# A change to a kernel

A Trainium2 kernel in raw Bass. Each change is traced through the code before it is run; then its result is given, and at the end why.

## The inputs

From the reference program:

~~~python
kernel_name = 'mk_macaron_d1_jaxref_r4_1d1b89'
~~~

The reference program's inputs, by name, type and shape:

~~~text
L0_attn_x: float32 [4, 1024, 256]
L0_attn_Wq: float32 [256, 256]
L0_attn_Wk: float32 [256, 256]
L0_attn_Wv: float32 [256, 256]
L0_attn_Wa: float32 [256, 512]
L0_attn_Wg: float32 [256, 256]
L0_attn_Wo: float32 [256, 256]
L0_attn_ln1_scale: float32 [256]
L0_attn_ln1_bias: float32 [256]
L0_attn_W1: float32 [256, 1024]
L0_attn_b1: float32 [1024]
L0_attn_W2: float32 [1024, 256]
L0_attn_b2: float32 [256]
L0_attn_ln2_scale: float32 [256]
L0_attn_ln2_bias: float32 [256]
L0_ffn_gate_w: float32 [256, 8]
L0_ffn_gate_b: float32 [8]
L0_ffn_w1: float32 [8, 256, 1024]
L0_ffn_b1: float32 [8, 1024]
L0_ffn_w2: float32 [8, 1024, 256]
L0_ffn_b2: float32 [8, 256]
~~~

## The kernel

This version passes the check below. Parts that the changes do not touch are left out, as marked.

~~~python
from contextlib import ExitStack
import concourse.bass as bass
from concourse import mybir
F32 = mybir.dt.float32
F32R = mybir.dt.float32r
BF16 = mybir.dt.bfloat16
I32 = mybir.dt.int32
ALU = mybir.AluOpType
ACT = mybir.ActivationFunctionType
AX = mybir.AxisListType.X
P = 128
BATCH, SEQ, D, F = 4, 1024, 256, 1024
N = BATCH * SEQ
NE, CAP = 8, 160
SLOTS = NE * CAP
KD, KF = D // P, F // P
NT = N // P
BT = 512
JT = BT // P
NB = N // BT
ST = SLOTS // P
GE = 4
NG = NE // GE
GT = GE * CAP // P
GS = GE * CAP
QT = 2
QW = QT * P
RE, IM, KK, VV, GG, QQ = range(6)
NPR = 6
WE = KD * F + KF * D
TWO_PI = 6.2831845
HALF_PI = 1.5707963
ROUND = 12582912.0
TINY = 1e-30
LN_EPS, LN_EPS_IN = 1e-6, 1e-5
BIG = 8192.0
class Chain:
    def __init__(self, eng, sem):
        self.eng, self.sem, self.base, self.n = eng, sem, 0, 0
    def step(self, ins):
        ins.then_inc(self.sem, 1)
        self.n += 1
        return self.n
    def after(self, n=None):
        n = self.n if n is None else n
        self.eng.wait_ge(self.sem, self.base + n)
    def link(self, ins):
        self.step(ins)
        self.after()
class Block:
    def __init__(self, i, c):
        self.i, self.c = i, c
        self.n = i * 2 + c
        self.par = c % 2
        self.turn = i + c // 2
    def plus(self, k):
        return Block(self.i, self.c + k)
class Semaphores:
    def __init__(self, nc):
        self.nc, self.all = nc, []
    def new(self, name):
        self.all.append(self.nc.alloc_semaphore(name=name))
        return self.all[-1]
    def __enter__(self):
        return self
    def __exit__(self, *_):
        self.nc.all_engine_barrier()
        self.nc.clear_and_free_semaphores(self.all)
        self.nc.all_engine_barrier()
def norm_rows(nc, out, x, mean, rstd):
    return nc.vector.tensor_scalar(out, x, mean, rstd, ALU.subtract, ALU.mult)
def macaron_kernel(nc, x, wq, wk, wv, wa, wg, wo, ln1_s, ln1_b, w1, b1, w2, b2, ln2_s, ln2_b,
                   gate_w, gate_b, ew1, eb1, ew2, eb2, out):
    x_mid = nc.dram_tensor("x_mid", [N, D], F32, kind="Internal").ap()
    z_mid = nc.dram_tensor("z_mid", [N, D], F32, kind="Internal").ap()
# ... lines 76 to 78 left out
    with ctx:
        def sb(name, shape, dt, c=ctx):
            return c.enter_context(nc.sbuf_tensor(name, shape, dt))
# ... lines 82 to 84 left out
            before=sb("before", [P, P], F32),
# ... lines 86 to 107 left out
        bank = [ctx.enter_context(nc.psum_tensor(f"bank{k}", [P, 512], F32)) for k in range(8)]
# ... lines 109 to 113 left out
def expert_half_step(nc, turn, src, dst, copy_from, bank, cst, ring0, gate_w, gate_b, ew1, eb1, ew2, eb2,
                     dense, dense_src):
    first = turn == 0
    with ExitStack() as ctx:
        sems = ctx.enter_context(Semaphores(nc))
        def sb(name, shape, dt):
            return ctx.enter_context(nc.sbuf_tensor(f"{name}_{turn}", shape, dt))
        def sem(name):
            return sems.new(f"{name}_{turn}")
# ... lines 123 to 134 left out
        run = sb("run", [P, NE, NT], F32)
# ... lines 136 to 140 left out
        gate = sb("gate", [P, ST], F32)
# ... lines 142 to 148 left out
        spare = sb("spare_v", [P, 1], F32)
# ... lines 150 to 179 left out
        def w1_of(s):
            return ring[s][:, 0:KD * F].rearrange("p (k f) -> p k f", k=KD)
        def w2_of(s):
            return ring[s][:, KD * F:WE].rearrange("p (m d) -> p m d", m=KF)
# ... lines 184 to 201 left out
        def raw_view(n):
            shape = pieces[n][1].shape
            return xc[n % 2][:].rearrange("p a b -> p (a b)")[:, 0:shape[1] * shape[2]].rearrange(
                "p (k n) -> p k n", k=shape[1])
        @block.sync
        def _(sp):
            if first:
                sp.dma_start(cst["gate_w"][:], gate_w.rearrange("(k p) e -> p k e", p=P)).then_inc(gp_in, 16)
                sp.dma_start(cst["gate_b"][:], gate_b.partition_broadcast(P)).then_inc(gp_in, 16)
                sp.dma_start(cst["eb"][:], eb1.rearrange("e (m p) -> (e m) p", p=P)).then_inc(gp_in, 16)
                sp.dma_start(cst["eb2r"][:], eb2.rearrange("e (m p) -> (e m) p", p=P)).then_inc(gp_in, 16)
                for k in range(2):
                    sp.dma_start(xc[k][:], src[k * BT:(k + 1) * BT, :].rearrange("(j p) d -> p j d", p=P)).then_inc(x_in[k], 16)
                with sp.Fori(1, NB // 2) as i:
                    for k in range(2):
                        rows = src[bass.ds(i * (2 * BT) + k * BT, BT), :].rearrange("(j p) d -> p j d", p=P)
                        sp.wait_ge(tp_ready, i * (2 * KD) + (k - 1) * KD)
                        sp.dma_start(xc[k][:], rows).then_inc(x_in[k], 16)
                sp.dma_start(dst, copy_from).then_inc(copied, 16)
            for e in range(NE):
                s = e % GE
                if e >= GE:
                    sp.wait_ge(down_ready, KD * (e - GE + 1))
                sp.dma_start(w1_of(s), ew1[e].rearrange("(k p) f -> p k f", p=P)).then_inc(w_in[s], 16)
                sp.dma_start(w2_of(s), ew2[e].rearrange("(m p) d -> p m d", p=P)).then_inc(w_in[s], 16)
                if first and e == GE - 1:
                    sp.wait_ge(xt_ready, NB * KD)
                    for n, (piece, _, _) in enumerate(pieces):
                        if n >= 2:
                            sp.wait_ge(raw_done, n - 1)
                        sp.dma_start(raw_view(n), piece).then_inc(raw_in[n % 2], 16)
        @block.gpsimd
        def _(pool):
            own = Chain(pool, gps)
            if first:
                def put(t, pattern, base=0, rows=0):
                    own.step(nc.gpsimd.iota(t, pattern=pattern, base=base, channel_multiplier=rows,
                                            allow_small_or_imprecise_dtypes=True))
                own.step(nc.gpsimd.memset(cst["ident"][:], 0.0))
                own.step(nc.gpsimd.memset(cst["before"][:], 1.0))
                own.step(nc.gpsimd.memset(cst["ones"][:], 1.0))
                own.step(nc.gpsimd.memset(cst["not_first"][:], 1.0))
                own.step(nc.gpsimd.memset(cst["eps_in"][:], LN_EPS_IN))
                own.step(nc.gpsimd.memset(cst["eps_ln"][:], LN_EPS))
                own.step(nc.gpsimd.memset(cst["minus_half"][:], -0.5))
                put(cst["iota_p"][:], [[1, P]])
                put(cst["desc"][:], [[-1, NE]], base=NE)
                put(cst["first_slot"][:], [[CAP, NE]])
                put(cst["tile_no"][:], [[1, ST]])
                put(cst["tok_t"][:], [[1, NT]], base=1)
                put(cst["tok_p"][:], [[0, 1]], rows=1)
                own.after()
                own.step(nc.gpsimd.affine_select(out=cst["ident"][:], in_=cst["ident"][:], compare_op=ALU.not_equal,
                                                 fill=1.0, base=0, pattern=[[-1, P]], channel_multiplier=1))
                own.step(nc.gpsimd.affine_select(out=cst["before"][:], in_=cst["before"][:], compare_op=ALU.is_gt,
                                                 fill=0.0, base=0, pattern=[[1, P]], channel_multiplier=-1))
                own.step(nc.gpsimd.memset(cst["not_first"][:, :, 0:1], 0.0))
                own.after()
                nc.gpsimd.memset(rs[:], 0.0).then_inc(made, 1)
                own.base, own.n = own.n, 0
                start = own.base
                with pool.Fori(0, NB) as i:
                    pool.wait_ge(var_ready, i + 1)
                    nc.gpsimd.tensor_tensor(rs[:, 0:JT], mv[:, 0:JT, 1], cst["eps_in"][:, 0:JT],
                                            ALU.add).then_inc(gps, 1)
                    pool.wait_ge(gps, i + (start + 1))
                    nc.gpsimd.tensor_tensor(rs[:, 0:JT], rs[:, 0:JT], cst["minus_half"][:, 0:JT],
                                            ALU.pow).then_inc(rstd_ready, 1)
                own.base, own.n = start + NB, 0
            pool.wait_ge(idx_ready, 1)
            for a in range(ST):
                nc.gpsimd.indirect_dma_start(
                    out=xg[:, a, :], out_offset=None, in_=src,
                    in_offset=bass.IndirectOffsetOnAxis(ap=idx_g[:, a:a + 1], axis=0)).then_inc(xg_in[a], 16)
            pool.wait_ge(gvar_ready, 1)
            own.link(nc.gpsimd.tensor_tensor(rs[:], mv[:, :, 1], cst["eps_in"][:], ALU.add))
            nc.gpsimd.tensor_tensor(rs[:], rs[:], cst["minus_half"][:], ALU.pow).then_inc(grstd_ready, 1)
            for n, (_, hi, lo) in enumerate(pieces):
                pool.wait_ge(raw_in[n % 2], 16 * (n // 2 + 1))
                nc.gpsimd.tensor_copy(hi, raw_view(n)).then_inc(raw_hi, 1)
                pool.wait_ge(raw_hi, n + 1)
                nc.gpsimd.tensor_tensor(lo, raw_view(n), hi.bitcast(F32), ALU.subtract).then_inc(raw_done, 1)
            if first:
                pool.wait_ge(copied, 16)
            for g in range(NG):
                for r in range(GT):
                    pool.wait_ge(xo_ready, g * GT + (r + 1))
                    nc.gpsimd.indirect_dma_start(
                        out=dst, out_offset=bass.IndirectOffsetOnAxis(ap=idx_grp[:, r:r + 1], axis=0),
                        in_=xo[:, r, :], in_offset=None, bounds_check=N - 1,
                        oob_is_err=False).then_inc(scattered, 16)
            pool.wait_ge(scattered, 16 * ST)
        @block.vector
        def _(v):
            own = Chain(v, dve)
            V = nc.vector
            if first:
# ... lines 299 to 301 left out
                own.step(V.tensor_copy(cst["b1t"][:], bank[4][:, 0:NE * KF]))
                V.tensor_copy(cst["b2t"][:], bank[4][:, NE * KF:NE * (KF + KD)]).then_inc(bt_done, 1)
                own.base, own.n = own.n, 0
                start, per = own.base, 2 * JT - 1
                with v.Fori(0, NB // 2) as i:
                    own.base = i * (2 * per) + start
                    for k in range(2):
# ... lines 309 to 327 left out
                        V.tensor_tensor(cst["logits"][:, bass.ds(i * (2 * JT) + k * JT, JT), :], lg, gb,
                                        ALU.add).then_inc(lg_done, 1)
                own.base, own.n = start + NB * per, 0
                v.wait_ge(lg_done, NB)
            lg = cst["logits"][:]
            def wide(t):
                return t[:].unsqueeze(2).to_broadcast([P, NT, NE])
            def small(c):
                return cst[c][:].unsqueeze(1).to_broadcast([P, NT, NE])
            top, total, prob, best, kept, slot, tile_f, row_f = r1
            own.link(V.reduce_max(top[:], lg, AX))
            V.tensor_tensor(r8[0][:], lg, wide(top), ALU.subtract).then_inc(shifted, 1)
            v.wait_ge(shifted, 1)
            own.link(V.tensor_scalar(r8[1][:], r8[0][:], 0.0, None, ALU.is_equal))
# ... lines 342 to 408 left out
            with v.Fori(0, NG) as g:
# ... lines 410 to 415 left out
                for r in range(GT):
                    v.wait_ge(otp_ready, g * GT + (r + 1))
                    V.scalar_tensor_tensor(xo[:, r, :], bank[6 + r % 2][:, 0:D], gate_grp[:, r:r + 1],
                                           xg[:, bass.ds(g * GT + r, 1), :].rearrange("p a d -> p (a d)"),
                                           ALU.mult, ALU.add).then_inc(xo_ready, 1)
                v.wait_ge(eo_done, g * (KD * GE) + KD * GE)
                v.wait_ge(scattered, g * (16 * GT) + 16 * GT)
        @block.scalar
        def _(act):
            S = nc.scalar
            if first:
                with act.Fori(0, NB) as i:
                    for k in range(KD):
                        act.wait_ge(tp_ready, KD * i + (k + 1))
                        S.activation(xt[:, k, :], bank[k][:], ACT.Copy).then_inc(xt_ready, 1)
            act.wait_ge(shifted, 1)
            S.activation(r8[2][:], r8[0][:], ACT.Exp).then_inc(exped, 1)
            for a in range(ST):
                act.wait_ge(gtp_ready, a + 1)
                S.activation(xdt[:, :, a * P:(a + 1) * P],
                             bank[a % 2][:, 0:KD * P].rearrange("p (k n) -> p k n", k=KD),
                             ACT.Copy).then_inc(xdt_ready, 1)
            with act.Fori(0, NG) as g:
                act.wait_ge(grp_ready, g + 1)
                def gelus(s):
                    for m in range(KF):
                        b = m % 4
                        act.wait_ge(up_ready[b], g * (2 * GE) + (2 * s + m // 4 + 1))
                        S.activation(hid[:, s % 2, m, :], bank[b][:, 0:CAP], ACT.Gelu_apprx_tanh,
                                     bias=b1_grp[:, s * KF + m:s * KF + m + 1]).then_inc(gelu_done[b], 1)
                def biases(s):
                    for d in range(KD):
                        act.wait_ge(down_ready, g * (GE * KD) + (s * KD + d + 1))
                        S.activation(eot[:, d, s * CAP:(s + 1) * CAP], bank[4 + d][:, 0:CAP], ACT.Identity,
                                     bias=b2_grp[:, s * KD + d:s * KD + d + 1]).then_inc(eo_done, 1)
                gelus(0)
                for s in range(1, GE):
                    gelus(s)
                    biases(s - 1)
                biases(GE - 1)
        @block.tensor
        def _(pe):
            T = nc.tensor
# ... lines 459 to 496 left out
            with pe.Fori(0, NG) as g:
                def up(s):
                    pe.wait_ge(w_in[s], g * 32 + 32)
                    for m in range(KF):
                        b = m % 4
                        if s or m >= 4:
                            pe.wait_ge(gelu_done[b], g * (2 * GE) + (2 * s + m // 4))
                        for k in range(KD):
                            ins = T.matmul(bank[b][:, 0:CAP], w1_of(s)[:, k, m * P:(m + 1) * P],
                                           xdt[:, k, bass.ds(g * GS + s * CAP, CAP)],
                                           start=k == 0, stop=k == KD - 1)
                        ins.then_inc(up_ready[b], 1)
                def down(s):
                    for b in range(4):
                        pe.wait_ge(gelu_done[b], g * (2 * GE) + (2 * s + 2))
                    for d in range(KD):
                        if s:
                            pe.wait_ge(eo_done, g * (GE * KD) + s * KD)
                        for m in range(KF):
                            ins = T.matmul(bank[4 + d][:, 0:CAP], w2_of(s)[:, m, d * P:(d + 1) * P],
                                           hid[:, s % 2, m, :], start=m == 0, stop=m == KF - 1)
                        ins.then_inc(down_ready, 1)
# ... lines 519 to 532 left out
def attention(nc, x_mid, z_mid, outf, bank, cst, dense, b1, b2, ln1_s, ln1_b, ln2_s, ln2_b):
    with ExitStack() as ctx:
        sems = ctx.enter_context(Semaphores(nc))
        def sb(name, shape, dt=F32):
            return ctx.enter_context(nc.sbuf_tensor(name, shape, dt))
        def sem(name):
            return sems.new(name)
# ... lines 540 to 547 left out
        ta, tb, tg, tc, td = (sb(f"t_{k}", [P, KD, BT]) for k in "abgcd")
# ... lines 549 to 565 left out
        tiny, quarter = sb("tiny", [P, 1]), sb("quarter", [P, 1])
        spare, spare_v = sb("spare", [P, 1]), sb("spare_w", [P, 1])
# ... lines 568 to 575 left out
        dve, actc, gps = sem("dve_own"), sem("act_own"), sem("gps_own")
# ... lines 577 to 587 left out
        turns, phi, rounded, frac, trig = sem("turns"), sem("phi"), sem("rounded"), sem("frac"), sem("trig")
        half_ready, ygf, ygh, yg_done = sem("half_ready"), sem("ygf"), sem("ygh"), sem("yg_done")
        wo_ready, o_attn_read = sem("wo_ready"), sem("o_attn_read")
        var = [sem(f"var{k}") for k in range(3)]
        rstd = [sem(f"rstd{k}") for k in range(3)]
        n_ready, nt_ready, yf_ready, yt_ready = sem("n_ready"), sem("nt_ready"), sem("yf_ready"), sem("yt_ready")
        up_ready = [sem(f"upq_ready{k}") for k in range(2)]
        gelu_done = [sem(f"geluq_done{k}") for k in range(2)]
        h_split, down_ready, o_ffn_read = sem("h_split"), sem("downq_ready"), sem("o_ffn_read")
        xb_ready, x_ready, x3_ready = sem("xb_ready"), sem("x_ready"), sem("x3_ready")
        x3t_ready, x3t_done, lgq_ready, lgq_done = sem("x3t_ready"), sem("x3t_done"), sem("lgq_ready"), sem("lgq_done")
        def wait(eng, s, value):
            if not isinstance(value, int) or value > 0:
                eng.wait_ge(s, value)
        def steps(b, n):
            def at(k, name, j=0):
                if n is None or 0 <= n + k < NB:
                    yield name, b.plus(k), j
            yield from at(-1, "load_quarter", 0)
            yield from at(-1, "wo", 0)
            yield from at(+1, "z_stats")
            yield from at(0, "square")
            yield from at(-2, "out_stats", 1)
            yield from at(-1, "load_quarter", 1)
            yield from at(-1, "mix_stats", 0)
            yield from at(0, "project", 4)
            yield from at(+1, "z_norm")
            yield from at(-2, "out_norm", 1)
            yield from at(-1, "mix_norm", 0)
            yield from at(0, "project", 5)
            yield from at(+1, "z_turn")
            yield from at(-1, "mix_turn", 0)
            yield from at(0, "root")
            yield from at(-2, "next_norm", 1)
            yield from at(-1, "mix_split", 0)
            yield from at(+1, "z_low")
            yield from at(0, "denominator")
            yield from at(-1, "up", 0)
            yield from at(0, "tangent", 0)
            yield from at(-1, "wo", 1)
            yield from at(-1, "up", 1)
            yield from at(0, "gate_half")
            yield from at(-2, "next_turn", 1)
            yield from at(0, "tangent", 1)
            yield from at(-1, "mix_stats", 1)
            yield from at(0, "gate")
            yield from at(-1, "up", 2)
            yield from at(+1, "project", 0)
            yield from at(-1, "up", 3)
            yield from at(-2, "logits", 1)
            yield from at(+2, "load_z")
            yield from at(0, "phase")
            yield from at(-1, "mix_norm", 1)
            yield from at(+1, "project", 1)
            yield from at(-1, "mix_turn", 1)
            yield from at(-1, "down", 0)
            yield from at(0, "turns")
            yield from at(0, "turned_back")
            yield from at(-1, "mix_split", 1)
            yield from at(-1, "out_stats", 0)
            yield from at(+1, "project", 2)
            yield from at(0, "scan", 0)
            yield from at(-1, "out_norm", 0)
            yield from at(-1, "up", 4)
            yield from at(0, "scan", 1)
            yield from at(-1, "up", 5)
            yield from at(-1, "next_norm", 0)
            yield from at(+1, "project", 3)
            yield from at(-1, "next_turn", 0)
            yield from at(0, "rotate")
            yield from at(-1, "up", 6)
            yield from at(-1, "up", 7)
            yield from at(0, "gated", 0)
            yield from at(-1, "logits", 0)
            yield from at(-1, "down", 1)
            yield from at(0, "gated", 1)
        def run(eng, do, own, per):
            def go(b, n):
                for name, at, j in steps(b, n):
                    if name in do:
                        do[name](at, j)
            for n in range(-2, 2):
                go(Block(0, n), n)
            first = own.base + own.n - per
            with eng.Fori(1, NB // 2 - 1) as i:
                own.base, own.n = i * per + first, 0
                for k in range(2):
                    go(Block(i, k), None)
                assert own.n == per, own.n
            own.base, own.n = first + (NB // 2 - 1) * per, 0
            for n in range(NB - 2, NB + 2):
                go(Block(0, n), n)
        block = ctx.enter_context(nc.Block())
        @block.sync
        def _(sp):
            sp.dma_start(ln1s_t[:], ln1_s.rearrange("(k p) -> p k", p=P),
                         allow_slow_non_contiguous=True).then_inc(par_in, 16)
            sp.dma_start(ln1b_t[:], ln1_b.rearrange("(k p) -> p k", p=P),
                         allow_slow_non_contiguous=True).then_inc(par_in, 16)
            sp.dma_start(b1_t[:], b1.rearrange("(k p) -> p k", p=P),
                         allow_slow_non_contiguous=True).then_inc(par_in, 16)
            sp.dma_start(ln2s_b[:], ln2_s.partition_broadcast(P)).then_inc(par_in, 16)
            sp.dma_start(ln2b_b[:], ln2_b.partition_broadcast(P)).then_inc(par_in, 16)
            sp.dma_start(b2_raw[0:1, :], b2.partition_broadcast(1)).then_inc(par_in, 16)
            sp.dma_start(b2_raw[32:33, :], b2.partition_broadcast(1)).then_inc(par_in, 16)
            def load_z(b, j):
                rows = x_mid[bass.ds(b.n * BT, BT), :].rearrange("(j p) d -> p j d", p=P)
                if b.c > 1 or not isinstance(b.i, int):
                    sp.wait_ge(zh_ready, (b.n - 1) * KD)
                    sp.wait_ge(z_stored[b.par], b.turn * 16)
                sp.dma_start(zb[b.par][:], rows).then_inc(z_in[b.par], 16)
            def load_quarter(b, q):
                r = bass.ds(b.n * BT + q * QW, QW)
                zrows = z_mid[r, :].rearrange("(j p) d -> p j d", p=P)
                xrows = x_mid[r, :].rearrange("(j p) d -> p j d", p=P)
                wait(sp, z_stored[b.par], b.turn * 16 + 16)
                wait(sp, x_ready, 2 * b.n - 1 + q)
                sp.dma_start(zr[q][:], zrows).then_inc(zr_in[q], 16)
                sp.dma_start(xr[q][:], xrows).then_inc(xr_in[q], 16)
            run(sp, dict(load_z=load_z, load_quarter=load_quarter), Chain(sp, gps), 0)
        @block.gpsimd
        def _(pool):
            G = nc.gpsimd
            own = Chain(pool, gps)
            own.step(G.memset(tiny[:], TINY))
            own.step(G.memset(quarter[:], HALF_PI))
            own.step(G.memset(spare[:], 0.5))
            own.step(G.memset(b2_hl[:].bitcast(F32), 0.0))
            own.step(G.memset(ones_r[:].bitcast(F32), 1.0))
            own.after()
            G.memset(rsz[:], 0.0).then_inc(par_ready, 1)
            def power(rs, mv, eps, n, done):
                own.link(G.tensor_tensor(rs[:], mv[:, :, 1], cst[eps][:, 0:n], ALU.add))
                G.tensor_tensor(rs[:], rs[:], cst["minus_half"][:, 0:n], ALU.pow).then_inc(done, 1)
            def z_stats(b, j):
                pool.wait_ge(zvar, b.n + 1)
                power(rsz, mvz, "eps_in", JT, zrstd)
            def z_norm(b, j):
                rows = z_mid[bass.ds(b.n * BT, BT), :].rearrange("(j p) d -> p j d", p=P)
                pool.wait_ge(z_ready, b.n + 1)
                pool.dma_start(rows, zb[b.par][:]).then_inc(z_stored[b.par], 16)
            def mix_stats(b, q):
                pool.wait_ge(var[0], 2 * b.n + (q + 1))
                power(rsq[0], mvq[0], "eps_ln", QT, rstd[0])
            def mix_norm(b, q):
                pool.wait_ge(xr_in[q], b.n * 16 + 16)
                G.tensor_tensor(xr[q][:], xr[q][:], ln2b_b[:].unsqueeze(1).to_broadcast([P, QT, D]),
                                ALU.add).then_inc(xb_ready, 1)
            def out_stats(b, q):
                pool.wait_ge(var[1], 2 * b.n + (q + 1))
                power(rsq[1], mvq[1], "eps_ln", QT, rstd[1])
            def out_norm(b, q):
                rows = outf[bass.ds(b.n * BT + q * QW, QW), :].rearrange("(j p) d -> p j d", p=P)
                pool.wait_ge(x_ready, 2 * b.n + (q + 1))
                pool.dma_start(rows, xo[:]).then_inc(o_stored, 16)
                pool.wait_ge(var[2], 2 * b.n + (q + 1))
                power(rsq[2], mvq[2], "eps_in", QT, rstd[2])
            pool.wait_ge(par_in, 16 * 7)
            run(pool, dict(z_stats=z_stats, z_norm=z_norm, mix_stats=mix_stats, mix_norm=mix_norm,
                           out_stats=out_stats, out_norm=out_norm), own, 2 * (1 + 2 * (1 + 2)))
            pool.wait_ge(o_stored, 16 * 2 * NB)
            for k in range(2):
                pool.wait_ge(z_stored[k], 16 * NB // 2)
        @block.vector
        def _(v):
            V = nc.vector
# ... lines 754 to 759 left out
            def stats(src, st, mv, n, done):
                for t in range(n):
                    own.step(V.bn_stats(st[:, t, :], src(t)))
                own.after()
                V.memset(spare_v[:], 0.0)
                for t in range(n):
                    ins = V.bn_aggr(mv[:, t, :], st[:, t, :])
                    if t < n - 1:
                        own.step(ins)
                ins.then_inc(done, 1)
            def z_stats(b, j):
                v.wait_ge(z_in[b.par], b.turn * 16 + 16)
                stats(lambda t: zb[b.par][:, t, :], stz, mvz, JT, zvar)
            def z_norm(b, j):
                z = zb[b.par]
                v.wait_ge(zvar, b.n + 1)
                v.wait_ge(zrstd, b.n + 1)
                for t in range(JT):
                    ins = norm_rows(nc, z[:, t, :], z[:, t, :], mvz[:, t, 0:1], rsz[:, t:t + 1])
                    if t < JT - 1:
                        own.step(ins)
                ins.then_inc(z_ready, 1)
            def z_low(b, j):
                for k in range(KD):
                    v.wait_ge(zh_ready, b.n * KD + (k + 1))
                    V.tensor_tensor(zt_l[:, k, :], proj[k][:], zt_h[:, k, :].bitcast(F32),
                                    ALU.subtract).then_inc(proj_read[k], 1)
            def project(b, j):
                h, i = divmod(j, 3)
                k, g = kv[b.par][:, h, :], qg[b.par][:, h, :]
# ... lines 790 to 795 left out
                if i == 2:
                    v.wait_ge(g_tanh, b.n * 2 + (h + 1))
                    V.scalar_tensor_tensor(g, g, 1.0, proj[0][:], ALU.add, ALU.mult).then_inc(proj_read[0], 1)
                    v.wait_ge(proj_read[0], use + (at + 3))
                    v.wait_ge(proj_ready[1], use + (at + 3))
                    V.tensor_tensor(g, g, proj[1][:], ALU.mult).then_inc(proj_read[1], 1)
            def square(b, j):
                for h in range(KD):
                    v.wait_ge(squares, b.n * 2 + (h + 1))
                    V.tensor_tensor(ta[:, h, :], ta[:, h, :], tb[:, h, :], ALU.add).then_inc(m2_ready, 1)
                    own.step(V.tensor_scalar(tg[:, h, :], re[:, h, :], 0.0, 0.5, ALU.is_ge, ALU.subtract))
            def denominator(b, j):
                own.after()
                for h in range(KD):
                    v.wait_ge(rho, b.n * 2 + (h + 1))
                    V.tensor_tensor(tg[:, h, :], tg[:, h, :], ta[:, h, :], ALU.mult).then_inc(signed, 1)
                for h in range(KD):
                    v.wait_ge(signed, b.n * 2 + (h + 1))
                    V.scalar_tensor_tensor(tc[:, h, :], tg[:, h, :], 2.0, re[:, h, :], ALU.mult,
                                           ALU.add).then_inc(den_done, 1)
            def tangent(b, h):
                v.wait_ge(den_done, b.n * 2 + (h + 1))
                own.link(V.reciprocal(tc[:, h, :], tc[:, h, :]))
                V.tensor_tensor(ta[:, h, :], im[:, h, :], tc[:, h, :], ALU.mult).then_inc(t_done, 1)
            def phase(b, j):
                own.after()
                for h in range(KD):
                    first = 0.0 if b.par == 0 else carry[:, h, 0:1]
                    v.wait_ge(turns, b.n * 2 + (h + 1))
                    V.tensor_tensor_scan(tb[:, h, :], ta[:, h, :], ta[:, h, :], first, ALU.add,
                                         ALU.add).then_inc(phi, 1)
            def whole(b, j):
                for h in range(KD):
                    v.wait_ge(rounded, b.n * 2 + (h + 1))
                    V.scalar_tensor_tensor(ta[:, h, :], tc[:, h, :], ROUND, tb[:, h, :], ALU.subtract,
                                           ALU.subtract, reverse1=True).then_inc(frac, 1)
            hs = range(KD)
            def gate(b, j):
                v.wait_ge(den_done, b.n * 2 + KD)
                for h in hs:
                    v.wait_ge(half_ready, b.n * 2 + (h + 1))
                    own.step(V.scalar_tensor_tensor(tg[:, h, :], tg[:, h, :], 0.0, tb[:, h, :], ALU.is_ge, ALU.add))
            def turned_back(b, j):
                k = kv[b.par]
                v.wait_ge(frac, b.n * 2 + KD)
                if b.par == 0:
                    own.link(V.tensor_copy(carry[:, :, 0:1], ta[:, :, BT - 1:BT]))
                for h in hs:
                    v.wait_ge(trig, b.n * 2 + (h + 1))
                    own.step(V.tensor_tensor(ta[:, h, :], td[:, h, :], k[:, h, :], ALU.mult))
                for h in hs:
                    own.step(V.tensor_tensor(tb[:, h, :], tc[:, h, :], k[:, h, :], ALU.mult))
            def scan(b, part):
                k = kv[b.par]
                out, src = (k, ta) if part == 0 else (ta, tb)
                own.after()
                for h in hs:
                    first = 0.0 if b.par == 0 else carry[:, h, 1 + part:2 + part]
                    own.step(V.tensor_tensor_scan(out[:, h, :], tg[:, h, :], src[:, h, :], first, ALU.mult, ALU.add))
            def rotate(b, j):
                k = kv[b.par]
                own.after()
                if b.par == 0:
                    own.step(V.tensor_copy(carry[:, :, 1:2], k[:, :, BT - 1:BT]))
                    own.step(V.tensor_copy(carry[:, :, 2:3], ta[:, :, BT - 1:BT]))
                    own.after()
                for h in hs:
                    own.step(V.tensor_tensor(k[:, h, :], k[:, h, :], td[:, h, :], ALU.mult))
                for h in hs:
                    own.step(V.tensor_tensor(ta[:, h, :], ta[:, h, :], tc[:, h, :], ALU.mult))
            def gated(b, part):
# ... lines 867 to 875 left out
                else:
                    for h in hs:
                        v.wait_ge(ygh, b.n * 2 + (h + 1))
                        V.tensor_tensor(yg_l[:, h, :], ta[:, h, :], yg_h[:, h, :].bitcast(F32),
                                        ALU.subtract).then_inc(yg_done, 1)
            def mix_stats(b, q):
                quarter_no = b.n * 2 + q
                v.wait_ge(wo_ready, quarter_no + 1)
                v.wait_ge(zr_in[q], b.n * 16 + 16)
                wait(v, nt_ready, quarter_no)
                V.tensor_tensor(vn[:], o_attn[:].rearrange("p (t d) -> p t d", t=QT), zr[q][:],
                                ALU.add).then_inc(o_attn_read, 1)
                v.wait_ge(o_attn_read, quarter_no + 1)
                stats(lambda t: vn[:, t, :], stq[0], mvq[0], QT, var[0])
            def mix_norm(b, q):
                quarter_no = b.n * 2 + q
                v.wait_ge(var[0], quarter_no + 1)
                v.wait_ge(rstd[0], quarter_no + 1)
                for t in range(QT):
                    ins = norm_rows(nc, vn[:, t, :], vn[:, t, :], mvq[0][:, t, 0:1], rsq[0][:, t:t + 1])
                    if t < QT - 1:
                        own.step(ins)
                ins.then_inc(n_ready, 1)
            def mix_split(b, q):
                quarter_no = b.n * 2 + q
                v.wait_ge(yf_ready, quarter_no + 1)
                wait(v, down_ready, quarter_no)
                V.tensor_tensor(yt_l[:], yf[:], yt_h[q][:].bitcast(F32), ALU.subtract).then_inc(yt_ready, 1)
            def up(b, j):
                q, m = divmod(j, KF // 2)
                v.wait_ge(gelu_done[m % 2], b.n * 4 + (2 * q + m // 2 + 1))
                pair = slice(2 * m, 2 * m + 2)
                V.tensor_tensor(ht_l[:, pair, :], hf[m % 2][:], ht_h[:, pair, :].bitcast(F32),
                                ALU.subtract).then_inc(h_split, 1)
            def out_stats(b, q):
                quarter_no = b.n * 2 + q
                o = o_ffn[:].rearrange("p (t d) -> p t d", t=QT)
# ... lines 913 to 921 left out
                ins.then_inc(o_ffn_read, 1)
            def out_norm(b, q):
                quarter_no = b.n * 2 + q
                v.wait_ge(o_ffn_read, quarter_no + 1)
# ... lines 926 to 935 left out
            def next_norm(b, q):
                quarter_no = b.n * 2 + q
                v.wait_ge(var[2], quarter_no + 1)
                v.wait_ge(rstd[2], quarter_no + 1)
                wait(v, x3t_ready, quarter_no)
                for t in range(QT):
                    ins = norm_rows(nc, x3[:, t, :], xo[:, t, :], mvq[2][:, t, 0:1], rsq[2][:, t:t + 1])
                    if t < QT - 1:
                        own.step(ins)
                ins.then_inc(x3_ready, 1)
            def logits(b, q):
                v.wait_ge(lgq_ready, b.n * 2 + (q + 1))
                V.tensor_tensor(cst["logits"][:, bass.ds(b.n * JT + q * QT, QT), :],
                                turn_x[:, 0:QT * NE].rearrange("p (t e) -> p t e", e=NE),
                                cst["gate_b"][:].unsqueeze(1).to_broadcast([P, QT, NE]), ALU.add).then_inc(lgq_done, 1)
            per_block = (2 * JT - 1) + (JT - 1) + 10 * KD
            per_quarter = (2 * QT - 1) + (QT - 1) + (3 * QT - 2) + (3 * QT - 2) + (QT - 1)
# ... lines 953 to 958 left out
        def _(act):
            S = nc.scalar
            own = Chain(act, actc)
            act.wait_ge(par_in, 16 * 7)
            act.wait_ge(par_ready, 1)
            def z_turn(b, j):
                for k in range(KD):
                    act.wait_ge(proj_ready[k], b.n * 7 + 1)
                    S.activation(zt_h[:, k, :], proj[k][:], ACT.Copy).then_inc(zh_ready, 1)
            def project(b, j):
                h, i = divmod(j, 3)
                k, g = kv[b.par][:, h, :], qg[b.par][:, h, :]
# ... lines 971 to 973 left out
                if i == 0:
                    if later:
                        wait(act, den_done, b.n * 2 + (h - 1))
                    S.activation(re[:, h, :], proj[0][:], ACT.Copy).then_inc(proj_read[0], 1)
                    act.wait_ge(proj_ready[1], at)
                    if later:
                        wait(act, t_done, b.n * 2 + (h - 1))
                    S.activation(im[:, h, :], proj[1][:], ACT.Copy).then_inc(proj_read[1], 1)
                if i == 1:
                    if b.c > 1 or not isinstance(b.i, int):
                        wait(act, yg_done, b.n * 2 + (h - 3))
                    S.activation(k, proj[0][:], ACT.Copy).then_inc(proj_read[0], 1)
                if i == 2:
                    S.activation(g, proj[0][:], ACT.Tanh, scale=0.5).then_inc(g_tanh, 1)
            def square(b, j):
                act.wait_ge(proj_read[0], b.n * 7 + 5)
                act.wait_ge(proj_read[1], b.n * 7 + 5)
                for h in range(KD):
                    if b.c > 0 or not isinstance(b.i, int):
                        wait(act, yg_done, b.n * 2 + (h - 1))
                    own.step(S.activation(ta[:, h, :], re[:, h, :], ACT.Square))
                    S.activation(tb[:, h, :], im[:, h, :], ACT.Square).then_inc(squares, 1)
            def root(b, j):
                for h in range(KD):
                    act.wait_ge(m2_ready, b.n * 2 + (h + 1))
                    S.activation(ta[:, h, :], ta[:, h, :], ACT.Sqrt, bias=tiny[:, 0:1]).then_inc(rho, 1)
            def phase(b, j):
                own.step(S.activation(spare[:], tiny[:], ACT.Sin))
                for h in range(KD):
                    act.wait_ge(t_done, b.n * 2 + (h + 1))
                    own.step(S.activation(ta[:, h, :], ta[:, h, :], ACT.Arctan))
                for h in range(KD):
                    own.after(own.n - 1 + h)
                    S.activation(ta[:, h, :], ta[:, h, :], ACT.Copy, scale=0.15915494309189535).then_inc(turns, 1)
            def whole(b, j):
                for h in range(KD):
                    act.wait_ge(phi, b.n * 2 + (h + 1))
                    S.activation(tc[:, h, :], tb[:, h, :], ACT.Copy, bias=ROUND).then_inc(rounded, 1)
                for h in range(KD):
                    act.wait_ge(frac, b.n * 2 + (h + 1))
                    own.step(S.activation(tb[:, h, :], ta[:, h, :], ACT.Abs))
                    own.step(S.activation(tc[:, h, :], ta[:, h, :], ACT.Sin, scale=TWO_PI))
                    own.after(own.n - 1)
                    S.activation(td[:, h, :], tb[:, h, :], ACT.Sin, scale=-TWO_PI, bias=quarter[:, 0:1]).then_inc(trig, 1)
            def gate_half(b, j):
                for h in range(KD):
                    act.wait_ge(signed, b.n * 2 + (h + 1))
                    own.step(S.activation(tb[:, h, :], tg[:, h, :], ACT.Tanh))
                for h in range(KD):
                    own.after(own.n - 1 + h)
                    S.activation(tb[:, h, :], tb[:, h, :], ACT.Copy, scale=0.5, bias=-0.5).then_inc(half_ready, 1)
            def gated(b, part):
                if part == 1:
                    return
                for h in range(KD):
                    act.wait_ge(ygf, b.n * 2 + (h + 1))
                    wait(act, wo_ready, b.n * 2)
                    S.activation(yg_h[:, h, :], ta[:, h, :], ACT.Copy).then_inc(ygh, 1)
            def mix_turn(b, q):
                quarter_no = b.n * 2 + q
                act.wait_ge(nt_ready, quarter_no + 1)
                wait(act, yt_ready, quarter_no)
                wait(act, down_ready, quarter_no - 1)
                for out in (yf, yt_h[q]):
                    for k in range(KD):
                        ins = S.activation(out[:, k, :], turn_n[:, k * QW:(k + 1) * QW], ACT.Identity,
                                           scale=ln1s_t[:, k:k + 1], bias=ln1b_t[:, k:k + 1])
                        if out is yf or k < KD - 1:
                            own.step(ins)
                ins.then_inc(yf_ready, 1)
            def up(b, j):
                q, m = divmod(j, KF // 2)
                act.wait_ge(up_ready[m % 2], b.n * 4 + (2 * q + m // 2 + 1))
                wait(act, h_split, b.n * 8 + (4 * q + (m - 1 if m > 1 else 0)))
                for t in range(2):
                    ins = S.activation(hf[m % 2][:, t, :], upb[m % 2][:, t * QW:(t + 1) * QW],
                                       ACT.Gelu_apprx_tanh, bias=b1_t[:, 2 * m + t:2 * m + t + 1])
                    own.step(ins)
                own.after()
                S.activation(ht_h[:, 2 * m:2 * m + 2, :], hf[m % 2][:], ACT.Copy).then_inc(gelu_done[m % 2], 1)
            def next_turn(b, q):
                quarter_no = b.n * 2 + q
                act.wait_ge(x3t_ready, quarter_no + 1)
                wait(act, lgq_ready, quarter_no)
                S.activation(x3t[:].rearrange("p k n -> p (k n)"), turn_x[:], ACT.Copy).then_inc(x3t_done, 1)
            run(act, dict(z_turn=z_turn, project=project, square=square, root=root, phase=phase, turns=whole,
                          gate_half=gate_half, gated=gated, mix_turn=mix_turn, up=up, next_turn=next_turn), own,
                2 * (2 + 7 + 2 + 2 * (3 + KF)))
        @block.tensor
        def _(pe):
            T = nc.tensor
            pe.wait_ge(par_ready, 1)
            def split_matmul(out, left, right, start, stop):
                T.matmul(out, left[0], right[0], start=start, stop=False)
                T.matmul(out, left[0], right[1], start=False, stop=False)
                return T.matmul(out, left[1], right[0], start=False, stop=stop)
            def z_turn(b, j):
                pe.wait_ge(z_ready, b.n + 1)
                for k in range(KD):
                    wait(pe, proj_read[k], b.n * 7)
                    for t in range(JT):
                        ins = T.transpose(proj[k][:, t * P:(t + 1) * P], zb[b.par][:, t, k * P:(k + 1) * P], ident[:])
                    ins.then_inc(proj_ready[k], 1)
            def project(b, j):
                h, i = divmod(j, 3)
                if i == 0:
                    pe.wait_ge(proj_read[1], b.n * 7 + (1 + 3 * h))
                for n in range(2):
                    wait(pe, proj_read[n], b.n * 7 + (1 + 3 * h + i))
                    c = slice((2 * i + n) * D + h * P, (2 * i + n) * D + (h + 1) * P)
                    for k in range(KD):
                        ins = split_matmul(proj[n][:], (w_in_h[:, k, c], w_in_l[:, k, c]),
                                           (zt_h[:, k, :], zt_l[:, k, :]), k == 0, k == KD - 1)
                    ins.then_inc(proj_ready[n], 1)
            def wo(b, q):
                quarter_no = b.n * 2 + q
                pe.wait_ge(yg_done, b.n * 2 + 2)
                wait(pe, o_attn_read, quarter_no)
                for t in range(QT):
                    c = slice((q * QT + t) * P, (q * QT + t + 1) * P)
                    for k in range(KD):
                        ins = split_matmul(o_attn[:, t * D:(t + 1) * D], (yg_h[:, k, c], yg_l[:, k, c]),
                                           (wo_h[:, k, :], wo_l[:, k, :]), k == 0, k == KD - 1)
                ins.then_inc(wo_ready, 1)
            def mix_turn(b, q):
                quarter_no = b.n * 2 + q
                pe.wait_ge(n_ready, quarter_no + 1)
                wait(pe, yf_ready, quarter_no)
                for k in range(KD):
                    for t in range(QT):
                        ins = T.transpose(turn_n[:, k * QW + t * P:k * QW + (t + 1) * P], vn[:, t, k * P:(k + 1) * P],
                                          ident[:])
                ins.then_inc(nt_ready, 1)
            def up(b, j):
                q, m = divmod(j, KF // 2)
                if m == 0:
                    pe.wait_ge(yt_ready, b.n * 2 + (q + 1))
                wait(pe, gelu_done[m % 2], b.n * 4 + (2 * q + m // 2))
                for t in range(2):
                    c = slice((2 * m + t) * P, (2 * m + t + 1) * P)
                    for k in range(KD):
                        ins = split_matmul(upb[m % 2][:, t * QW:(t + 1) * QW], (w1_h[:, k, c], w1_l[:, k, c]),
                                           (yt_h[q][:, k, :], yt_l[:, k, :]), k == 0, k == KD - 1)
                ins.then_inc(up_ready[m % 2], 1)
# ... lines 1118 to 1132 left out
            def next_turn(b, q):
                quarter_no = b.n * 2 + q
                pe.wait_ge(x3_ready, quarter_no + 1)
                wait(pe, lgq_done, quarter_no)
                for k in range(KD):
                    for t in range(QT):
                        ins = T.transpose(turn_x[:, k * QW + t * P:k * QW + (t + 1) * P], x3[:, t, k * P:(k + 1) * P],
                                          ident[:])
                ins.then_inc(x3t_ready, 1)
            def logits(b, q):
                pe.wait_ge(x3t_done, b.n * 2 + (q + 1))
                for t in range(QT):
                    for k in range(KD):
                        ins = T.matmul(turn_x[:, t * NE:(t + 1) * NE], x3t[:, k, t * P:(t + 1) * P],
                                       cst["gate_w"][:, k, :], start=k == 0, stop=k == KD - 1)
                ins.then_inc(lgq_ready, 1)
            run(pe, dict(z_turn=z_turn, project=project, wo=wo, mix_turn=mix_turn, up=up, down=down,
                         next_turn=next_turn, logits=logits), Chain(pe, actc), 0)
_INS = ["L0_attn_x", "L0_attn_Wq", "L0_attn_Wk", "L0_attn_Wv", "L0_attn_Wa", "L0_attn_Wg", "L0_attn_Wo",
# ... lines 1152 to 1154 left out
def kernel(**inputs):
# ... lines 1156 to 1160 left out
    for name in _INS:
        a = np.ascontiguousarray(inputs[name])
        arrays[f"in_{name}"] = a
        args.append(nc.dram_tensor(f"in_{name}", a.shape, mybir.dt.from_np(a.dtype), kind="ExternalInput").ap())
    args.append(nc.dram_tensor("out_0", (BATCH, SEQ, D), F32, kind="ExternalOutput").ap())
# ... lines 1166 to 1169 left out
~~~

## The check

Each version is built for the chip and then run in the instruction-level simulator with its race detector on. The run must end, and the outputs must be finite and agree with the reference within bounds. A version can fail by a data race, a semaphore race, a deadlock, NaN or inf, wrong values, a read of memory that it has not written, or a refusal by the build. The simulator fills memory that was never written with NaN and refuses most reads of bytes that still belong to an earlier tile. The race detector takes semaphore waits and drains, with what follows from them, as order. Queue order serves between TensorE's matmuls and transposes, except in the row-tile case below; on another engine it does not order a compute instruction's write after an earlier compute instruction's read, whatever the distance. It also counts as data races, when nothing orders them, two engines on one PSUM bank and 32-partition quadrant, reads included; two matmuls from different row tiles of one tiling mode into one bank and quadrant; and two Pool instructions in which different Q7 cores both read or both write the same 16 partitions, the cores being counted from each operand's start partition. A wait on an engine's compute instruction covers its earlier compute instructions. Most reads of SBUF or PSUM bytes last written under another tensor's name are refused, padding included.

## Change 1, to the kernel above

~~~diff
--- before.py
+++ after.py
@@ -603,53 +603,54 @@
             def at(k, name, j=0):
                 if n is None or 0 <= n + k < NB:
                     yield name, b.plus(k), j
+            yield from at(+1, "z_stats")
+            yield from at(0, "square")
             yield from at(-1, "load_quarter", 0)
             yield from at(-1, "wo", 0)
-            yield from at(+1, "z_stats")
-            yield from at(0, "square")
+            yield from at(0, "root")
+            yield from at(+1, "z_norm")
             yield from at(-2, "out_stats", 1)
             yield from at(-1, "load_quarter", 1)
             yield from at(-1, "mix_stats", 0)
             yield from at(0, "project", 4)
-            yield from at(+1, "z_norm")
+            yield from at(-1, "mix_norm", 0)
+            yield from at(-1, "mix_turn", 0)
+            yield from at(0, "denominator")
+            yield from at(0, "gate_half")
+            yield from at(-1, "mix_split", 0)
+            yield from at(0, "project", 5)
             yield from at(-2, "out_norm", 1)
-            yield from at(-1, "mix_norm", 0)
-            yield from at(0, "project", 5)
             yield from at(+1, "z_turn")
-            yield from at(-1, "mix_turn", 0)
-            yield from at(0, "root")
+            yield from at(+1, "z_low")
             yield from at(-2, "next_norm", 1)
-            yield from at(-1, "mix_split", 0)
-            yield from at(+1, "z_low")
-            yield from at(0, "denominator")
             yield from at(-1, "up", 0)
             yield from at(0, "tangent", 0)
+            yield from at(-1, "up", 1)
             yield from at(-1, "wo", 1)
-            yield from at(-1, "up", 1)
-            yield from at(0, "gate_half")
+            yield from at(-1, "mix_stats", 1)
+            yield from at(+1, "project", 0)
+            yield from at(-1, "up", 2)
             yield from at(-2, "next_turn", 1)
             yield from at(0, "tangent", 1)
-            yield from at(-1, "mix_stats", 1)
-            yield from at(0, "gate")
-            yield from at(-1, "up", 2)
-            yield from at(+1, "project", 0)
+            yield from at(-1, "mix_norm", 1)
             yield from at(-1, "up", 3)
             yield from at(-2, "logits", 1)
             yield from at(+2, "load_z")
+            yield from at(+1, "project", 1)
             yield from at(0, "phase")
-            yield from at(-1, "mix_norm", 1)
-            yield from at(+1, "project", 1)
+            yield from at(0, "rounding")
+            yield from at(0, "turns")
             yield from at(-1, "mix_turn", 1)
             yield from at(-1, "down", 0)
-            yield from at(0, "turns")
+            yield from at(0, "gate")
             yield from at(0, "turned_back")
             yield from at(-1, "mix_split", 1)
-            yield from at(-1, "out_stats", 0)
             yield from at(+1, "project", 2)
             yield from at(0, "scan", 0)
-            yield from at(-1, "out_norm", 0)
+            yield from at(-1, "out_stats", 0)
             yield from at(-1, "up", 4)
             yield from at(0, "scan", 1)
+            yield from at(-1, "out_norm", 0)
             yield from at(-1, "up", 5)
             yield from at(-1, "next_norm", 0)
             yield from at(+1, "project", 3)
@@ -818,16 +819,15 @@
                 own.link(V.reciprocal(tc[:, h, :], tc[:, h, :]))
                 V.tensor_tensor(ta[:, h, :], im[:, h, :], tc[:, h, :], ALU.mult).then_inc(t_done, 1)
             def phase(b, j):
-                own.after()
                 for h in range(KD):
                     first = 0.0 if b.par == 0 else carry[:, h, 0:1]
                     v.wait_ge(turns, b.n * 2 + (h + 1))
-                    V.tensor_tensor_scan(tb[:, h, :], ta[:, h, :], ta[:, h, :], first, ALU.add,
+                    V.tensor_tensor_scan(td[:, h, :], ta[:, h, :], ta[:, h, :], first, ALU.add,
                                          ALU.add).then_inc(phi, 1)
             def whole(b, j):
                 for h in range(KD):
                     v.wait_ge(rounded, b.n * 2 + (h + 1))
-                    V.scalar_tensor_tensor(ta[:, h, :], tc[:, h, :], ROUND, tb[:, h, :], ALU.subtract,
+                    V.scalar_tensor_tensor(ta[:, h, :], tc[:, h, :], ROUND, td[:, h, :], ALU.subtract,
                                            ALU.subtract, reverse1=True).then_inc(frac, 1)
             hs = range(KD)
             def gate(b, j):
@@ -843,6 +843,7 @@
                 for h in hs:
                     v.wait_ge(trig, b.n * 2 + (h + 1))
                     own.step(V.tensor_tensor(ta[:, h, :], td[:, h, :], k[:, h, :], ALU.mult))
+                own.after(own.n - KD)
                 for h in hs:
                     own.step(V.tensor_tensor(tb[:, h, :], tc[:, h, :], k[:, h, :], ALU.mult))
             def scan(b, part):
@@ -997,6 +998,7 @@
                 for h in range(KD):
                     act.wait_ge(m2_ready, b.n * 2 + (h + 1))
                     S.activation(ta[:, h, :], ta[:, h, :], ACT.Sqrt, bias=tiny[:, 0:1]).then_inc(rho, 1)
+                own.step(S.activation(spare[:], tiny[:], ACT.Gelu_apprx_tanh))
             def phase(b, j):
                 own.step(S.activation(spare[:], tiny[:], ACT.Sin))
                 for h in range(KD):
@@ -1005,16 +1007,18 @@
                 for h in range(KD):
                     own.after(own.n - 1 + h)
                     S.activation(ta[:, h, :], ta[:, h, :], ACT.Copy, scale=0.15915494309189535).then_inc(turns, 1)
+            def rounding(b, j):
+                for h in range(KD):
+                    act.wait_ge(phi, b.n * 2 + (h + 1))
+                    S.activation(tc[:, h, :], td[:, h, :], ACT.Copy, bias=ROUND).then_inc(rounded, 1)
             def whole(b, j):
                 for h in range(KD):
-                    act.wait_ge(phi, b.n * 2 + (h + 1))
-                    S.activation(tc[:, h, :], tb[:, h, :], ACT.Copy, bias=ROUND).then_inc(rounded, 1)
-                for h in range(KD):
                     act.wait_ge(frac, b.n * 2 + (h + 1))
-                    own.step(S.activation(tb[:, h, :], ta[:, h, :], ACT.Abs))
+                    own.step(S.activation(td[:, h, :], ta[:, h, :], ACT.Abs))
                     own.step(S.activation(tc[:, h, :], ta[:, h, :], ACT.Sin, scale=TWO_PI))
                     own.after(own.n - 1)
-                    S.activation(td[:, h, :], tb[:, h, :], ACT.Sin, scale=-TWO_PI, bias=quarter[:, 0:1]).then_inc(trig, 1)
+                    S.activation(td[:, h, :], td[:, h, :], ACT.Sin, scale=-TWO_PI, bias=quarter[:, 0:1]).then_inc(trig, 1)
+                own.step(S.activation(spare[:], tiny[:], ACT.Gelu_apprx_tanh))
             def gate_half(b, j):
                 for h in range(KD):
                     act.wait_ge(signed, b.n * 2 + (h + 1))
@@ -1056,9 +1060,9 @@
                 act.wait_ge(x3t_ready, quarter_no + 1)
                 wait(act, lgq_ready, quarter_no)
                 S.activation(x3t[:].rearrange("p k n -> p (k n)"), turn_x[:], ACT.Copy).then_inc(x3t_done, 1)
-            run(act, dict(z_turn=z_turn, project=project, square=square, root=root, phase=phase, turns=whole,
+            run(act, dict(z_turn=z_turn, project=project, square=square, root=root, phase=phase, rounding=rounding, turns=whole,
                           gate_half=gate_half, gated=gated, mix_turn=mix_turn, up=up, next_turn=next_turn), own,
-                2 * (2 + 7 + 2 + 2 * (3 + KF)))
+                2 * (13 + 2 * (3 + KF)))
         @block.tensor
         def _(pe):
             T = nc.tensor
~~~

### Trace

1. Hunks in order.
 - `steps`: the common list is permuted. `root`, `denominator`, `gate_half` and `mix_turn 0` move up. `gate` moves behind `turns`. `mix_stats 1` and `project(+1, 0)` move up, and `out_stats(-1, 0)` and `out_norm(-1, 0)` move down. A name `rounding` is added.
 - Vector `phase`: `own.after()` is removed, and the scan writes `td` instead of `tb`.
 - Vector `whole`: reads `td` instead of `tb`.
 - Vector `turned_back`: gains `own.after(own.n - KD)` before the `tb` products.
 - Scalar `root`: a Gelu on `spare` with `own.step`.
 - Scalar `rounding`: split out of `whole`, reads `td`, writes `tc`.
 - Scalar `whole`: Abs goes to `td`, the second Sin runs in place on `td`, and a Gelu on `spare` follows.
 - Scalar `run`: registers `rounding`; its count becomes `2 * (13 + 2 * (3 + KF))`.

2. Chain counts. Scalar steps per block: `square` 2, `root` 1, `phase` 1+2, `whole` 2·2+1, `gate_half` 2, which is 13. Per quarter, `mix_turn` gives 3 of its 4 activations and four `up` calls give 2 each, which is 8 = KF. Two blocks give 2·(13+22) = 70, equal to the new constant, so `assert own.n == per` holds. `rounding` makes no step. On the vector engine only waits were removed or added, so its constant is untouched.

3. Can the removed `own.after()` in `phase` leave the write of `td` unordered after older reads? Readers of `td` in block b-1 are `turned_back` and `rotate`, both `own.step`. Between `rotate(b-1)` and `phase(b)` the vector queue runs `denominator(b)`, which opens with `own.after()` and so waits for every prior step. `tangent` adds `own.link`. The scalar engine's last access to `td` in b-1 was the one behind `trig`, awaited in `turned_back`. The write is ordered.

4. Follow `td` inside block b. The scan of half h increments `phi`; scalar `rounding` waits `phi` at 2b+h+1 and increments `rounded`; vector `whole` waits that, reads `td` and `tc`, and increments `frac`; scalar `whole` waits `frac` at 2b+h+1 before Abs overwrites `td[:, h]`. This covers the vector read, and through `rounded` also the scalar engine's own earlier read. The in-place Sin follows `own.after(own.n - 1)`: Abs and the `tc` Sin are the last two steps, so `own.n - 1` names Abs. The products wait `trig`, and a wait on that instruction covers the earlier `tc` Sin.

5. `tc`. `rounding` overwrites the reciprocal that `tangent` read. Its `phi` came after `turns`, and scalar `phase` waited `t_done` for both halves before that. The later Sin into `tc` is behind `frac`, which follows the vector read of `tc`. Closed by `act.wait_ge(frac, b.n * 2 + (h + 1))`.

6. `tb`, now live longer. `gate_half` fills it and `gate` reads it after `turns`. Who writes it between? Formerly the scan and Abs; both now use `td`. No other printed writer falls in that span. Next, `turned_back` writes `tb` on the same queue after `gate` read it, and queue order does not serve there. For par 1, with g steps up to and including `gate`, the `ta` loop makes own.n = g+2, and `own.after(own.n - KD)` waits for g. For par 0 the carry link adds one step before the loop and is included too. That orders the writes after both reads by `gate`.

7. `tg`. `gate` writes it in place. `denominator`'s read ends before `den_done` at 2b+2, and the scalar Tanh read ends before `half_ready`. `scan` opens with `own.after()`, which covers the `gate` steps, so it reads finished values. `square(b+1)` rewrites `tg` after `rotate`'s `own.after()`, which covers the scans.

8. `spare`, written three times per block by one engine: are the writes ordered? Root's Gelu to phase's Sin: `gate_half` waits its own Tanh steps between. Sin to whole's Gelu: `own.after(own.n - 1)` in `phase`. Whole's Gelu to the next root's Gelu: in the steady loop `up` waits. In the prologue at n=0 there is no `up(-1)`. There `square(1)` waits `proj_read[0]` at 7+5 = 12, whose last increment is the scalar copy of `project(1, 3)`, issued after that Gelu; a wait on it covers the Gelu. Nothing reads `spare`, and `tiny` is written before `par_ready`. The Trainium skill's ScalarE page says functions share table sets loaded before use, so the extra Gelu touches values nowhere.

9. Deadlock. All engines follow one list, so a dependency pointing backward cannot close a cycle.
 - `root` needs `m2_ready` from `square`: earlier.
 - `denominator` needs `rho`: earlier; `gate_half` needs `signed`: earlier.
 - `project(+1, 0)` needs `den_done` and `t_done` 2b+1: `denominator` and `tangent 0` are earlier. `tangent 1` precedes `project(+1, 3)`.
 - `z_turn(+1)` needs `proj_read` 7(b+1): `project 5` is earlier.
 - `mix_stats(-1, 1)` needs `wo 1` and `mix_turn 0`: both earlier.
 - `mix_split 1` needs `down_ready` 2(b-1)+1: `down 0` is earlier.
 - `next_norm(-2, 1)` needs pool `out_norm(-2, 1)`: earlier.

10. One forward case: `load_quarter(-1, 1)` waits `x_ready` 2(b-1), for quarter (b-2, 1). The line that increments `x_ready` is not printed; at the latest it would be `out_norm(-2, 1)`, listed afterwards. Only the sync queue stands there. Of the vector and pool steps in between, `mix_stats 0` and `mix_norm 0` ask the sync queue only for `zr_in[0]` and `xr_in[0]`, loaded by the earlier `load_quarter(-1, 0)`. They proceed, so no cycle forms.

11. Moved mix and output steps. `mix_norm(-1, 0)` now precedes `out_norm(-2, 1)`; the pool writes `xr[0]`, while quarter 1 uses index 1. `vn` is rewritten by `mix_stats 1` only after `nt_ready` of quarter 0. `scan 1` overwrites `ta` after its own `own.after()`, with `out_stats` in between harmless. `down(-1, 0)` stands after `out_stats(-2, 1)` and before `out_stats(-1, 0)`, as the handover of `o_ffn` wants. The bodies of `out_stats`, `out_norm`, `down` and part of `project` and `gated` are left out and are not guessed at.

12. Operands and space. `td` has the shape of `tb`, [P, KD, BT] in SBUF, and was already an operand of both engines; nothing new is allocated. Arithmetic is unchanged: the same scan, rounding, Abs and Sin on another buffer.

13. Weighing: no unordered pair, cycle or changed value follows from the printed lines. The riskiest new access is the `tb` write in `turned_back` after the late `gate` read, closed by `own.after(own.n - KD)`; next is the `td` scan write, closed by `denominator`'s `own.after()`. The forecast is that the version passes, with the hidden output lines as the remaining doubt.

Verdict before the run: it passes the check (chance of passing: 86 in 100).

### Result

The version passed the check.

## Why change 1 passed

A near version failed with a data race:

~~~text
RaceCondition: Single-core race (core 0)
WRITE(t_b) without proper synchronization with prior op READ(t_b) which is DVE instruction #344, but this WRITE is only synchronized with DVE instructions through #343.
Prior Instruction I-1952 : DVE TensorScalarPtr wait:S[half_ready]>=3 out=[dt.float32@t_g_set:[[1024, 128], [1, 512]]] in=[dt.float32@t_g_set:[[1024, 128], [1, 512]], 0, dt.float32@t_b_set:[[1024, 128], [1, 512]]] op0=AluOpType.is_ge reverse0=False op1=AluOpType.add reverse1=False apply_transpose=False is_tensor_scalar_addr=False is_scalar_tensor_tensor=True is_tensor_tensor_scan=False negate_second_output=False  update:S[dve_own]++1
[cut]
~~~

From that version to this one:

~~~diff
--- before.py
+++ after.py
@@ -844,4 +844,5 @@
                     v.wait_ge(trig, b.n * 2 + (h + 1))
                     own.step(V.tensor_tensor(ta[:, h, :], td[:, h, :], k[:, h, :], ALU.mult))
+                own.after(own.n - KD)
                 for h in hs:
                     own.step(V.tensor_tensor(tb[:, h, :], tc[:, h, :], k[:, h, :], ALU.mult))
~~~

The easiest place to break is `t_b` inside one block. `gate` now stands after `turns`, directly before `turned_back`. Its `scalar_tensor_tensor` reads `tb`, and `turned_back` then overwrites `tb` on the same vector queue. In the starting kernel `gate` came before `phase`, whose `own.after()` waited for it. The change moves `gate` and removes that wait.

The check's rule decides: off TensorE, queue order does not order a compute instruction's write after an earlier compute instruction's read, whatever the distance.

The near version lacks only `own.after(own.n - KD)`. Its message names a `WRITE(t_b)` against DVE #344, which waits `half_ready>=3` and updates `dve_own`. That is `gate` with b.n = 1, h = 0, since 1·2+1 = 3. Synchronization reached only #343, likely the last vector `whole` of that block, known through `frac` and `trig`. Block 1 has par 1, so the `own.link` on the carry copy, which covers `gate` when par is 0, does not run.

With g steps up to and including `gate`, the `ta` loop leaves own.n = g+2, and the new line waits for g. For par 0 it waits for g+1. Both cover `gate`'s two reads before the first write of `tb`.

The scan's new target is safe too: before `phase`, `denominator` opens with `own.after()`, which covers `rotate`'s reads of `td`.

On a chip. No chip run of this version is shown, and a pass in the simulator leaves that open.

The trace in hindsight. The forecast was right, and step 6 decided it: it found the pair in the near version's message, singled out par 1 and derived the closing wait.

Step 3 is false in "Readers of `td` in block b-1 are `turned_back` and `rotate`, both `own.step`": vector `whole` now reads `td` too and increments `frac`, not the chain. `v.wait_ge(frac, b.n * 2 + KD)` in `turned_back` orders that read, so the conclusion stands.

Step 8 misquotes `phase`: the line is `own.after(own.n - 1 + h)`; with h = 0 it gives the same wait.

Steps 9 to 11 touched left-out lines of `project`, `out_norm`, `out_stats` and `down`. Step 11's "harmless" for `out_stats` and step 10's unseen `x_ready` increment are open doubts that the pass settles for the checker only.

To carry over. When a reordering puts a buffer's reader next to its overwriter on one non-TensorE queue and drops an `own.after()` that stood between them, check that a remaining wait reaches the reader's chain step, for each block parity separately.
